# Rope stage of the second projection: two-bank rotary products with a three-plane cos/sin table, and one odd-half sum moved from VectorE to GpSimd

A Trainium2 kernel in raw Bass, reviewed for correctness before it was run.

## The reference

~~~python
import numpy as np
import jax
import jax.numpy as jnp
def _softmax(x, axis=-1):
    return jax.nn.softmax(x, axis=axis)
def _gelu(x):
    return jax.nn.gelu(x, approximate=True)
def _silu(x):
    return jax.nn.silu(x)
def _sigmoid(x):
    return jax.nn.sigmoid(x)
def _layernorm(x, axis=-1, eps=1e-05):
    m = jnp.mean(x, axis=axis, keepdims=True)
    v = jnp.var(x, axis=axis, keepdims=True)
    return (x - m) / jnp.sqrt(v + eps)
def _scatter_add(tgt, idx, src, axis=0):
    return tgt.at[idx].add(src)
def _segment_sum(src, seg, n):
    return jax.ops.segment_sum(src, seg, n)
kernel_name = 'mk_hybrid_d1_jaxref_r4_0144c8'
def setup_inputs(seed: int=0):
    np.random.seed(seed)
    _w = jnp.asarray
    def _L0_attn_a_setup():
        import jax, jax.numpy as jnp
        import numpy as np
        D_MODEL = 256
        N_HEADS = 16
        SEQ_LEN = 512
        BATCH = 4
        D_HEAD = D_MODEL // N_HEADS
        key = jax.random.key(seed)
        ks = jax.random.split(key, 5)
        s = 1.0 / np.sqrt(D_MODEL)
        x = jax.random.normal(ks[0], (BATCH, SEQ_LEN, D_MODEL), dtype=jnp.float32)
        W_qkv = jax.random.uniform(ks[1], (3 * D_MODEL, D_MODEL), jnp.float32, -s, s)
        b_qkv = jax.random.uniform(ks[2], (3 * D_MODEL,), jnp.float32, -s, s)
        W_o = jax.random.uniform(ks[3], (D_MODEL, D_MODEL), jnp.float32, -s, s)
        b_o = jax.random.uniform(ks[4], (D_MODEL,), jnp.float32, -s, s)
        return {'x': x, 'W_qkv': W_qkv, 'b_qkv': b_qkv, 'W_o': W_o, 'b_o': b_o}
    _L0_attn_a_in = _L0_attn_a_setup()
    def _L0_attn_b_setup():
        import jax, jax.numpy as jnp
        import numpy as np
        D_MODEL = 256
        NUM_HEADS = 16
        LOCAL_WINDOW = 128
        GLOBAL_STRIDE = 64
        B, T = (4, 512)
        def _rope_tables(T, d_head, base=10000.0):
            half = d_head // 2
            pos = jnp.arange(T, dtype=jnp.float32)[:, None]
            inv_freq = 1.0 / base ** (jnp.arange(half, dtype=jnp.float32) / half)
            ang = pos * inv_freq[None, :]
            return (jnp.cos(ang), jnp.sin(ang))
        def _rope_apply(x, cos_h, sin_h):
            xe = x[..., 0::2]
            xo = x[..., 1::2]
            re = xe * cos_h - xo * sin_h
            ro = xe * sin_h + xo * cos_h
            return jnp.stack([re, ro], axis=-1).reshape(x.shape)
        key = jax.random.key(seed)
        k1, k2, k3 = jax.random.split(key, 3)
        x = jax.random.normal(k1, (B, T, D_MODEL), dtype=jnp.float32)
        W_qkv = jax.random.normal(k2, (D_MODEL, 3 * D_MODEL), dtype=jnp.float32) * D_MODEL ** (-0.5)
        W_out = jax.random.normal(k3, (D_MODEL, D_MODEL), dtype=jnp.float32) * D_MODEL ** (-0.5)
        b_out = jnp.zeros((D_MODEL,), dtype=jnp.float32)
        return {'x': x, 'W_qkv': W_qkv, 'W_out': W_out, 'b_out': b_out}
    _L0_attn_b_in = _L0_attn_b_setup()
    def _L0_ffn_setup():
        import jax, jax.numpy as jnp
        import numpy as np
        BLOCK = 16
        _GRID = jnp.array([0.0, 0.5, 1.0, 1.5, 2.0, 3.0, 4.0, 6.0], dtype=jnp.float32)
        _MID = jnp.array([0.25, 0.75, 1.25, 1.75, 2.5, 3.5, 5.0], dtype=jnp.float32)
        def fp4_quant_dequant(x):
            shape = x.shape
            xb = x.reshape(shape[:-1] + (shape[-1] // BLOCK, BLOCK))
            scale = jnp.max(jnp.abs(xb), axis=-1, keepdims=True) / 6.0
            scale = jnp.maximum(scale, jnp.float32(1e-12))
            xn = xb / scale
            idx = jnp.searchsorted(_MID, jnp.abs(xn))
            q = _GRID[idx] * jnp.sign(xn) * scale
            return q.reshape(shape)
        def fp4_linear(x, w):
            xq = fp4_quant_dequant(x)
            wq = fp4_quant_dequant(w)
            return jnp.einsum('bsk,nk->bsn', xq, wq)
        key = jax.random.key(seed)
        k1, k2, k3, k4 = jax.random.split(key, 4)
        H, I = (256, 704)
        x = jax.random.normal(k1, (4, 1024, H), dtype=jnp.float32)
        w_gate = jax.random.normal(k2, (I, H), dtype=jnp.float32) * 0.02
        w_up = jax.random.normal(k3, (I, H), dtype=jnp.float32) * 0.02
        w_down = jax.random.normal(k4, (H, I), dtype=jnp.float32) * 0.02
        return {'x': x, 'w_gate': w_gate, 'w_up': w_up, 'w_down': w_down}
    _L0_ffn_in = _L0_ffn_setup()
    _d = {'L0_attn_a_x': _L0_attn_a_in['x'], 'L0_attn_a_W_qkv': _L0_attn_a_in['W_qkv'], 'L0_attn_a_b_qkv': _L0_attn_a_in['b_qkv'], 'L0_attn_a_W_o': _L0_attn_a_in['W_o'], 'L0_attn_a_b_o': _L0_attn_a_in['b_o'], 'L0_attn_b_W_qkv': _L0_attn_b_in['W_qkv'], 'L0_attn_b_W_out': _L0_attn_b_in['W_out'], 'L0_attn_b_b_out': _L0_attn_b_in['b_out'], 'L0_ffn_w_gate': _L0_ffn_in['w_gate'], 'L0_ffn_w_up': _L0_ffn_in['w_up'], 'L0_ffn_w_down': _L0_ffn_in['w_down']}
    _x0 = _d['L0_attn_a_x']
    _d['L0_attn_a_x'] = jax.random.normal(jax.random.fold_in(jax.random.key(seed), 1), (8, 1024, 256), dtype=_x0.dtype)
    del _x0
    return _d
def reference(L0_attn_a_x, L0_attn_a_W_qkv, L0_attn_a_b_qkv, L0_attn_a_W_o, L0_attn_a_b_o, L0_attn_b_W_qkv, L0_attn_b_W_out, L0_attn_b_b_out, L0_ffn_w_gate, L0_ffn_w_up, L0_ffn_w_down):
    def _L0_attn_a_ref(x, W_qkv, b_qkv, W_o, b_o):
        import jax, jax.numpy as jnp
        import numpy as np
        D_MODEL = 256
        N_HEADS = 16
        SEQ_LEN = 512
        BATCH = 4
        D_HEAD = D_MODEL // N_HEADS
        b, t, d = x.shape
        qkv = x @ W_qkv.T + b_qkv
        qkv = qkv.reshape(b, t, 3, N_HEADS, D_HEAD)
        Q, K, V = jnp.moveaxis(qkv, 2, 0)
        Q = Q.transpose(0, 2, 1, 3)
        K = K.transpose(0, 2, 1, 3)
        V = V.transpose(0, 2, 1, 3)
        scores = jnp.einsum('bhqd,bhkd->bhqk', Q, K) / np.sqrt(D_HEAD)
        causal = jnp.triu(jnp.full((t, t), -jnp.inf, dtype=scores.dtype), k=1)
        attn = jax.nn.softmax(scores + causal, axis=-1)
        O = jnp.einsum('bhqk,bhkd->bhqd', attn, V)
        O = O.transpose(0, 2, 1, 3).reshape(b, t, d)
        return O @ W_o.T + b_o
    def _L0_attn_b_ref(x, W_qkv, W_out, b_out):
        import jax, jax.numpy as jnp
        import numpy as np
        D_MODEL = 256
        NUM_HEADS = 16
        LOCAL_WINDOW = 128
        GLOBAL_STRIDE = 64
        B, T = (4, 512)
        def _rope_tables(T, d_head, base=10000.0):
            half = d_head // 2
            pos = jnp.arange(T, dtype=jnp.float32)[:, None]
            inv_freq = 1.0 / base ** (jnp.arange(half, dtype=jnp.float32) / half)
            ang = pos * inv_freq[None, :]
            return (jnp.cos(ang), jnp.sin(ang))
        def _rope_apply(x, cos_h, sin_h):
            xe = x[..., 0::2]
            xo = x[..., 1::2]
            re = xe * cos_h - xo * sin_h
            ro = xe * sin_h + xo * cos_h
            return jnp.stack([re, ro], axis=-1).reshape(x.shape)
        Bx, Tx, C = x.shape
        H = NUM_HEADS
        dh = C // H
        qkv = x @ W_qkv
        qkv = qkv.reshape(Bx, Tx, 3, H, dh)
        q, k, v = (qkv[:, :, 0], qkv[:, :, 1], qkv[:, :, 2])
        q = jnp.transpose(q, (0, 2, 1, 3))
        k = jnp.transpose(k, (0, 2, 1, 3))
        v = jnp.transpose(v, (0, 2, 1, 3))
        cos_h, sin_h = _rope_tables(Tx, dh)
        q = _rope_apply(q, cos_h, sin_h)
        k = _rope_apply(k, cos_h, sin_h)
        scores = jnp.einsum('bhtd,bhkd->bhtk', q, k) / jnp.sqrt(jnp.float32(dh))
        lw = min(LOCAL_WINDOW, Tx)
        gs = max(1, GLOBAL_STRIDE)
        q_idx = jnp.arange(Tx)
        k_idx = jnp.arange(Tx)
        rel = k_idx[None, :] - q_idx[:, None]
        local_ok = (rel <= 0) & (rel >= -(lw - 1))
        key_global = (k_idx % gs == 0)[None, :]
        query_is_global = (q_idx % gs == 0)[:, None]
        allowed = (local_ok | key_global | query_is_global) & (rel <= 0)
        allowed = allowed[None, None, :, :]
        scores = jnp.where(allowed, scores, jnp.float32(-1000000000.0))
        w = jax.nn.softmax(scores, axis=-1)
        out = jnp.einsum('bhtk,bhkd->bhtd', w, v)
        out = jnp.transpose(out, (0, 2, 1, 3)).reshape(Bx, Tx, C)
        return out @ W_out + b_out
    def _L0_ffn_ref(x, w_gate, w_up, w_down):
        import jax, jax.numpy as jnp
        import numpy as np
        BLOCK = 16
        _GRID = jnp.array([0.0, 0.5, 1.0, 1.5, 2.0, 3.0, 4.0, 6.0], dtype=jnp.float32)
        _MID = jnp.array([0.25, 0.75, 1.25, 1.75, 2.5, 3.5, 5.0], dtype=jnp.float32)
        def fp4_quant_dequant(x):
            shape = x.shape
            xb = x.reshape(shape[:-1] + (shape[-1] // BLOCK, BLOCK))
            scale = jnp.max(jnp.abs(xb), axis=-1, keepdims=True) / 6.0
            scale = jnp.maximum(scale, jnp.float32(1e-12))
            xn = xb / scale
            idx = jnp.searchsorted(_MID, jnp.abs(xn))
            q = _GRID[idx] * jnp.sign(xn) * scale
            return q.reshape(shape)
        def fp4_linear(x, w):
            xq = fp4_quant_dequant(x)
            wq = fp4_quant_dequant(w)
            return jnp.einsum('bsk,nk->bsn', xq, wq)
        gate = fp4_linear(x, w_gate)
        y = fp4_linear(x, w_up)
        h = jax.nn.silu(gate) * y
        return fp4_linear(h, w_down)
    x = L0_attn_a_x
    x = x + _L0_attn_a_ref(_layernorm(x, axis=-1), L0_attn_a_W_qkv, L0_attn_a_b_qkv, L0_attn_a_W_o, L0_attn_a_b_o)
    x = x + _L0_ffn_ref(_layernorm(x, axis=-1), L0_ffn_w_gate, L0_ffn_w_up, L0_ffn_w_down)
    x = x + _L0_attn_b_ref(_layernorm(x, axis=-1), L0_attn_b_W_qkv, L0_attn_b_W_out, L0_attn_b_b_out)
    x = x + _L0_ffn_ref(_layernorm(x, axis=-1), L0_ffn_w_gate, L0_ffn_w_up, L0_ffn_w_down)
    return x
_drawn_inputs = setup_inputs
def setup_inputs(seed=0):
    import zlib
    import numpy as np
    out = dict(_drawn_inputs(seed))
    spreads = {'L0_attn_b_b_out': (0.0, 0.1)}
    factors = {}
    for name, (base, spread) in spreads.items():
        noise = np.random.default_rng([zlib.crc32(name.encode()), seed]).standard_normal(out[name].shape)
        drawn = base * np.exp(spread * noise) if base else spread * noise
        out[name] = jnp.asarray(drawn.astype(out[name].dtype))
    for name, factor in factors.items():
        out[name] = (out[name] * factor).astype(out[name].dtype)
    return out
~~~

## The kernel before

This version passed the check below.

Parts that the change does not touch are left out, as marked.

~~~python
from contextlib import ExitStack
import numpy as np
import concourse.bass as bass
from concourse import mybir
F32 = mybir.dt.float32
BF16 = mybir.dt.bfloat16
ALU = mybir.AluOpType
ACT = mybir.ActivationFunctionType
AX = mybir.AxisListType
P = 128
BATCH, T, D = 8, 1024, 256
H, DH = 16, 16
F = 704
BLK = 16
TOK = BATCH * T
NT = TOK // P
DC = D // P
QT = T // P
HQ = 4
NG = H // HQ
NQ = BATCH * NG
EPS = 1e-5
SCALE = DH ** -0.5
NEG = -1e30
WINDOW, STRIDE = 128, 64
F_CHUNKS = [(0, 128), (128, 128), (256, 128), (384, 128), (512, 96), (608, 96)]
WROWS = 88
Q_PART = [0, 0, 1, 1, 0, 2]
K_PART = [0, 1, 0, 1, 2, 0]
NP6 = len(Q_PART)
KROWS = NP6 * DH
UP = float(2 ** 22)
TIE_DOWN = 1.0 - 2.0 ** -23
class Tile:
    def __init__(self, pair, u):
        self.t = pair * 2 + u
        self.half = pair
        self.p = u
def pipeline(eng, count, last_lag, step):
# ... lines 40 to 45 left out
    for s in range(head):
        step(fixed(s))
    with eng.Fori(head // 2, count // 2) as pair:
        for u in range(2):
            step(lambda lag, u=u: Tile(pair + (u - lag) // 2, (u - lag) % 2))
    for s in range(count, count + last_lag):
        step(fixed(s))
# ... lines 53 to 62 left out
class Core:
    def __init__(self, nc, ctx):
        self.nc, self.ctx, self.named = nc, ctx, {}
    def sb(self, name, shape, dt=F32):
        return self.ctx.enter_context(self.nc.sbuf_tensor(name, shape, dt))
    def sem(self, name):
        if name not in self.named:
            self.named[name] = self.ctx.enter_context(self.nc.semaphore(name))
        return self.named[name]
    def zero_semaphores(self):
# ... lines 73 to 79 left out
        with self.nc.Block() as block:
            @block.gpsimd
            def _(pool):
                for first, end in runs:
# ... lines 84 to 90 left out
def weight_stage(nc, core, bank, const_loads, w_gate, w_up, w_down, ident, wgT, wuT, wdT, bo_sb, brow, pick):
    with ExitStack() as mem:
        def sb(name, shape, dt=F32):
            return mem.enter_context(nc.sbuf_tensor(name, shape, dt))
# ... lines 95 to 103 left out
        quantised = {k: core.sem(f"w_quantised_{k}") for k in "gud"}
        turned = core.sem("w_turned")
        copied = core.sem("w_copied")
        cleared = core.sem("w_rows_cleared")
# ... lines 108 to 118 left out
        with nc.Block() as block:
# ... lines 120 to 128 left out
            def _(act):
# ... lines 130 to 132 left out
                for i, (k, c0, cw, dst) in enumerate(turns):
                    act.wait_ge(turned, i + 1)
                    src = bank[0:cw, i % 8, 0:rows[k]]
                    nc.scalar.activation(dst, src, ACT.Copy).then_inc(copied, 1)
            def scaled_back(eng, k):
                eng.tensor_tensor(blocks(w[k][:, :]), blocks(v2[k][:, :]), spread(s22[k][:, :]),
                                  ALU.mult).then_inc(quantised[k], 1)
            @block.gpsimd
            def _(pool):
                for row in brow:
                    nc.gpsimd.memset(row[:, :], 0.0).then_inc(cleared, 1)
                nc.gpsimd.memset(pick[:, :], 0.0).then_inc(cleared, 1)
                pool.wait_ge(cleared, 3)
                for j in range(3):
                    nc.gpsimd.memset(pick[32 * j:32 * j + 1, :], 1.0).then_inc(cleared, 1)
                pool.wait_ge(cleared, 6)
                for k in "gu":
                    pool.wait_ge(steps[k], 6)
                    scaled_back(nc.gpsimd, k)
            @block.vector
            def _(dve):
                def scale(k):
# ... lines 155 to 157 left out
                    dve.wait_ge(steps[k], 1)
                    nc.vector.tensor_scalar(s22[k][:, :], amax[k][:, :], UP / 6.0, 1e-12 * UP, ALU.mult,
                                            ALU.max).then_inc(steps[k], 1)
                    dve.wait_ge(steps[k], 2)
                    nc.vector.reciprocal(rinv[k][:, :], s22[k][:, :]).then_inc(steps[k], 1)
                    dve.wait_ge(steps[k], 3)
                    nc.vector.scalar_tensor_tensor(blocks(v2[k][:, :]), blocks(w[k][:, :]), TIE_DOWN,
                                                   spread(rinv[k][:, :]), ALU.mult, ALU.mult).then_inc(steps[k], 1)
                def round_to_grid(k):
                    dve.wait_ge(mag_made, "gud".index(k) + 1)
                    nc.vector.scalar_tensor_tensor(sum_[k][:, :], mag[k][:, :], 1.0, v2[k][:, :], ALU.max,
                                                   ALU.add).then_inc(steps[k], 1)
                    dve.wait_ge(steps[k], 5)
                    nc.vector.scalar_tensor_tensor(v2[k][:, :], mag[k][:, :], 1.0, sum_[k][:, :], ALU.max,
# ... lines 172 to 196 left out
            def _(pe):
                pe.wait_ge(consts, 16 * len(const_loads))
                for i, (k, c0, cw, dst) in enumerate(turns):
# ... lines 200 to 203 left out
                    nc.tensor.transpose(bank[0:cw, i % 8, 0:r], w[k][:, c0:c0 + cw],
                                        ident[0:r, 0:r]).then_inc(turned, 1)
def in_line(count, last_lag, step):
    for s in range(count + last_lag):
        step(lambda lag, s=s: Tile((s - lag) // 2, (s - lag) % 2) if 0 <= s - lag < count else None)
def project_stage(nc, core, bank, name, x_dram, w_sb, bias_col, bias_v, rope_dram, ident, parts_dram, v_dram):
    A4, W, NCH = 4, 4 * P, 4
    NU = TOK // W
    rope = rope_dram is not None
    with ExitStack() as mem:
        def sb(nm, shape, dt=F32, n=2):
            return [mem.enter_context(nc.sbuf_tensor(f"{name}_{nm}{i}", shape, dt)) for i in range(n)]
        xin, xn = sb("xin", [P, A4, D]), sb("xn", [P, A4, D])
        st, mv = sb("st", [P, A4, 6]), sb("mv", [P, A4, 2])
        var, rstd, shift = sb("var", [P, A4]), sb("rstd", [P, A4]), sb("shift", [P, A4])
        half = sb("mhalf", [P, A4], n=1)[0]
        xT = sb("xT", [P, DC, A4, P])
        vs = sb("vs", [P, NG, A4, HQ * DH])
        part = [sb(f"part{j}_", [P, NCH, W], BF16) for j in range(3)]
        rest = sb("rest", [P, NCH, W])
        if rope:
            tab = sb("tab", [P, 2, T], n=1)[0]
            turned = sb("turned", [P, NCH, W])
            prod = sb("prod", [P, 2, 4, W], n=1)[0]
        ps_xT = bank[:, 0:2, :].rearrange("p c (a t) -> p c a t", t=P)
        ps_qk = bank[:, 2:6, :]
        ps_v = bank[:, 6:8, :].rearrange("p b (a n) -> p (b a) n", a=2)
        s = {k: core.sem(f"{name[0]}_{k}") for k in (
            "const_ready", "tab_loaded", "stats_steps", "var_ready", "rstd_ready", "shift_ready", "xn_ready",
            "xT_turned", "xT_copied", "qk_done", "v_done", "prod_ready", "even_ready", "odd_ready",
            "part0_ready", "rest_ready", "part1_ready", "part2_ready", "v_ready")}
        x_loaded, v_stored = core.sems(f"{name[0]}_x_loaded"), core.sems(f"{name[0]}_v_stored")
        part_stored = [core.sems(f"{name[0]}_part{j}_stored") for j in range(3)]
        LOAD, NORM, TURN, MUL, CUT, STORE = 0, 1, 2, 3, 4 if rope else 3, 4
        x_v = x_dram.rearrange("(u a p) d -> u p a d", a=A4, p=P)
        v_v = v_dram.rearrange("b g p (c a) n -> b c p g a n", a=A4)
        if rope:
            parts_v = parts_dram.rearrange("j (q p e) (u t) -> j u q p e t", p=P, e=2, t=W)
        else:
            parts_v = parts_dram.rearrange("j (q e p) (u t) -> j u q p e t", p=P, e=2, t=W)
        with nc.Block() as block:
            @block.sync
            def _(sp):
                if rope:
                    sp.dma_start(tab[:, :, :], rope_dram.rearrange("p (w t) -> p w t", w=2)).then_inc(s["tab_loaded"], 16)
                def step(at):
                    if (k := at(LOAD)):
                        need(sp, s["xn_ready"], k.t - 1)
                        sp.dma_start(xin[k.p][:, :, :], x_v[k.t]).then_inc(x_loaded[k.p], 16)
                    if (k := at(STORE)):
                        sp.wait_ge(s["v_ready"], k.t + 1)
                        sp.dma_start(v_v[k.t // 2, k.t % 2], vs[k.p][:, :, :, :]).then_inc(v_stored[k.p], 16)
                        for q in range(2):
                            for j in range(3):
                                sp.wait_ge(s[f"part{j}_ready"], k.t * NCH + 2 * q + 2)
                                sp.dma_start(parts_v[j, k.t, q],
                                             part[j][k.p][:, 2 * q:2 * q + 2, :]).then_inc(part_stored[j][k.p], 16)
                in_line(NU, STORE, step)
                for q in range(2):
                    sp.wait_ge(v_stored[q], 16 * (NU // 2))
                    for j in range(3):
                        sp.wait_ge(part_stored[j][q], 32 * (NU // 2))
            @block.gpsimd
            def _(pool):
                nc.gpsimd.memset(half[:, :], -0.5).then_inc(s["const_ready"], 1)
                pool.wait_ge(s["const_ready"], 1)
                def last_part(c, i):
                    pool.wait_ge(s["part1_ready"], c.t * NCH + i + 1)
                    if i == 0:
                        need(pool, part_stored[2][c.p], c.half * 32)
                    nc.gpsimd.tensor_tensor(part[2][c.p][:, i, :], rest[c.p][:, i, :], part[1][c.p][:, i, :],
                                            ALU.subtract).then_inc(s["part2_ready"], 1)
                def even(m, i):
                    pool.wait_ge(s["prod_ready"], m.t * 4 + 2 * i + 1)
                    need(pool, s["rest_ready"], (m.t - 2) * NCH + 2 * i + 1)
                    nc.gpsimd.tensor_tensor(turned[m.p][:, 2 * i, :], prod[:, i, 0, :], prod[:, i, 1, :],
                                            ALU.subtract).then_inc(s["even_ready"], 1)
                def step(at):
                    k, m, c = at(NORM), at(MUL), at(CUT)
                    if k:
                        pool.wait_ge(s["var_ready"], k.t + 1)
                        nc.gpsimd.tensor_tensor(rstd[k.p][:, :], var[k.p][:, :], half[:, :],
                                                ALU.pow).then_inc(s["rstd_ready"], 1)
                    if c:
                        for i in range(2 if rope else 4):
                            last_part(c, i)
                    if rope and m:
                        even(m, 0)
                    if rope and c:
                        for i in (2, 3):
                            last_part(c, i)
                    if rope and m:
                        even(m, 1)
                in_line(NU, STORE, step)
            @block.vector
            def _(dve):
                def stats(k):
                    dve.wait_ge(x_loaded[k.p], (k.half + 1) * 16)
                    for a in range(A4):
                        nc.vector.bn_stats(st[k.p][:, a, :], xin[k.p][:, a, :]).then_inc(s["stats_steps"], 1)
                    for a in range(A4):
                        dve.wait_ge(s["stats_steps"], k.t * 2 * A4 + a + 1)
                        nc.vector.bn_aggr(mv[k.p][:, a, :], st[k.p][:, a, :]).then_inc(s["stats_steps"], 1)
                    dve.wait_ge(s["stats_steps"], (k.t + 1) * 2 * A4)
                    nc.vector.tensor_scalar(var[k.p][:, :], mv[k.p][:, :, 1], EPS, None,
                                            ALU.add).then_inc(s["var_ready"], 1)
                def make_shift(k):
                    dve.wait_ge(s["rstd_ready"], k.t + 1)
                    nc.vector.scalar_tensor_tensor(shift[k.p][:, :], mv[k.p][:, :, 0], -1.0, rstd[k.p][:, :],
                                                   ALU.mult, ALU.mult).then_inc(s["shift_ready"], 1)
                def cut(c, i):
                    dve.wait_ge(s["part0_ready"], c.t * NCH + i + 1)
                    need(dve, s["part2_ready"], (c.t - 2) * NCH + i + 1)
                    if rope:
                        nc.vector.tensor_tensor(rest[c.p][:, i, :], turned[c.p][:, i, :], part[0][c.p][:, i, :],
                                                ALU.subtract).then_inc(s["rest_ready"], 1)
                    else:
                        nc.vector.scalar_tensor_tensor(rest[c.p][:, i, :], ps_qk[:, i, :], bias_col[:, i:i + 1],
                                                       part[0][c.p][:, i, :], ALU.add,
                                                       ALU.subtract).then_inc(s["rest_ready"], 1)
                def products(m, i):
                    dve.wait_ge(s["qk_done"], m.t * NCH + 2 * i + 2)
                    need(dve, s["even_ready"], (m.t - 1) * 2 + i + 1)
                    need(dve, s["odd_ready"], (m.t - 1) * 2 + i + 1)
                    cos, sin = (tab[:, w, m.p * W:(m.p + 1) * W] for w in range(2))
                    nc.vector.tensor_tensor(prod[:, i, 0, :], ps_qk[:, 2 * i, :], cos, ALU.mult)
                    nc.vector.tensor_tensor(prod[:, i, 1, :], ps_qk[:, 2 * i + 1, :], sin,
                                            ALU.mult).then_inc(s["prod_ready"], 1)
                    nc.vector.tensor_tensor(prod[:, i, 2, :], ps_qk[:, 2 * i, :], sin, ALU.mult)
                    nc.vector.tensor_tensor(prod[:, i, 3, :], ps_qk[:, 2 * i + 1, :], cos,
                                            ALU.mult).then_inc(s["prod_ready"], 1)
                def odd(m, i):
                    dve.wait_ge(s["prod_ready"], m.t * 4 + 2 * i + 2)
                    need(dve, s["part0_ready"], (m.t - 2) * NCH + 2 * i + 2)
                    nc.vector.tensor_tensor(turned[m.p][:, 2 * i + 1, :], prod[:, i, 2, :], prod[:, i, 3, :],
                                            ALU.add).then_inc(s["odd_ready"], 1)
                def add_bias(m):
                    dve.wait_ge(s["v_done"], m.t + 1)
                    need(dve, v_stored[m.p], m.half * 16)
                    nc.vector.tensor_tensor(
                        vs[m.p][:, :, :, :].rearrange("p g a n -> p a g n"), ps_v.rearrange("p a (g n) -> p a g n", g=NG),
                        bias_v[:, :].rearrange("p (g n) -> p g n", g=NG).unsqueeze(1).to_broadcast(
                            [P, A4, NG, HQ * DH]), ALU.add).then_inc(s["v_ready"], 1)
                def step(at):
                    k, m, c, done = at(NORM), at(MUL), at(CUT), at(STORE)
                    if not rope:
                        if done:
                            add_bias(done)
                        if k:
# ... lines 353 to 357 left out
                        if c:
                            for i in range(1, NCH):
                                cut(c, i)
                        return
                    if k:
                        stats(k)
                    if c:
                        cut(c, 0)
                        cut(c, 1)
                    if k:
                        make_shift(k)
                    if m:
                        products(m, 0)
                        odd(m, 0)
                    if c:
                        cut(c, 2)
                        cut(c, 3)
                    if m:
                        products(m, 1)
                        odd(m, 1)
                if rope:
                    dve.wait_ge(s["tab_loaded"], 16)
                in_line(NU, STORE, step)
            @block.scalar
            def _(act):
                def first_part(c, i):
                    if i == 0:
                        need(act, part_stored[0][c.p], c.half * 32)
                    if rope:
                        act.wait_ge(s[("even_ready", "odd_ready")[i % 2]], c.t * 2 + i // 2 + 1)
                        nc.scalar.activation(part[0][c.p][:, i, :], turned[c.p][:, i, :],
                                             ACT.Copy).then_inc(s["part0_ready"], 1)
                    else:
                        act.wait_ge(s["qk_done"], c.t * NCH + i + 1)
                        nc.scalar.activation(part[0][c.p][:, i, :], ps_qk[:, i, :], ACT.Identity,
                                             bias=bias_col[:, i:i + 1]).then_inc(s["part0_ready"], 1)
                def next_part(c, i):
                    act.wait_ge(s["rest_ready"], c.t * NCH + i + 1)
                    if i == 0:
                        need(act, part_stored[1][c.p], c.half * 32)
# ... lines 398 to 407 left out
                def step(at):
                    k, t, c, done = at(NORM), at(TURN), at(CUT), at(STORE)
                    if rope and done:
                        act.wait_ge(s["v_done"], done.t + 1)
                        need(act, v_stored[done.p], done.half * 16)
                        nc.scalar.activation(vs[done.p][:, :, :, :].rearrange("p g a n -> p a g n"),
                                             ps_v.rearrange("p a (g n) -> p a g n", g=NG), ACT.Copy).then_inc(s["v_ready"], 1)
                    if c:
                        first_part(c, 0)
                        if rope:
                            first_part(c, 1)
                            next_part(c, 0)
# ... lines 420 to 427 left out
                    if k:
                        for a in range(A4):
                            normalise(k, a)
                    if c and not rope:
                        first_part(c, 3)
                    if c and not rope:
                        next_part(c, 2)
                    if t:
                        act.wait_ge(s["xT_turned"], t.t + 1)
                        need(act, s["v_done"], t.t - 1)
                        nc.scalar.activation(xT[t.p][:, :, :, :], ps_xT, ACT.Copy).then_inc(s["xT_copied"], 1)
                    if c and rope:
                        next_part(c, 2)
                    if c:
# ... lines 442 to 444 left out
            def _(pe):
                def step(at):
                    m, t = at(MUL), at(TURN)
                    if m:
                        pe.wait_ge(s["xT_copied"], m.t + 1)
                        for i in range(NCH):
                            if rope:
                                need(pe, s["prod_ready"], (m.t - 1) * 4 + 2 * (i // 2) + 2)
                            else:
                                need(pe, s["rest_ready"], (m.t - 1) * NCH + i + 1)
                            for c in range(DC):
                                ins = nc.tensor.matmul(ps_qk[:, i, :], w_sb[:, c, i * P:(i + 1) * P],
                                                       xT[m.p][:, c, :, :].rearrange("p a t -> p (a t)"),
                                                       start=(c == 0), stop=(c == DC - 1))
# ... lines 459 to 494 left out
MAX_UNITS = max_units()
EXP_UNITS = exp_units()
LAST_EXP = {kc: max(i for i, u in enumerate(EXP_UNITS) if u[0:2] == kc) for kc in {u[0:2] for u in EXP_UNITS}}
PV_UNITS = sorted(LAST_EXP)
HALF_DONE = [PV_UNITS.index((3, 0)), PV_UNITS.index((7, 1))]
N_PV = len(PV_UNITS)
PROBS = 5
RING = 4
DENSE_BANKS = {"e": 3, "m": 3}
def plan(tasks, hop, banks):
# ... lines 505 to 512 left out
    for key, task in tasks.items():
        free[task[0]], order[task[0]] = 0.0, []
        open_.setdefault(task[0], set())
        if not task[2]:
            open_[task[0]].add(key)
    made, taken = {line: [] for line in banks}, {line: [] for line in banks}
    def from_when(key):
# ... lines 520 to 528 left out
    for _ in range(len(tasks)):
# ... lines 530 to 539 left out
        for u in users[key]:
            waiting[u] -= 1
            ready[u] = max(ready[u], end + (0 if tasks[u][0] == eng else hop))
            if not waiting[u]:
                open_[tasks[u][0]].add(u)
    return order, {line: {key: i for i, key in enumerate(keys)} for line, keys in made.items()}
def prob_user(n, k):
# ... lines 547 to 584 left out
DENSE_PLAN, DENSE_SEQ = plan(dense_tasks(), 250, DENSE_BANKS)
def attend_stage(nc, core, bank, name, parts_dram, v_dram, o_dram, rden_dram, ident, ident_b, mask):
    with ExitStack() as mem:
        def sb(nm, shape, dt=F32, n=2):
            return [mem.enter_context(nc.sbuf_tensor(f"{name}_{nm}{i}", shape, dt)) for i in range(n)]
# ... lines 590 to 616 left out
        with nc.Block() as block:
            @block.sync
            def _(sp):
# ... lines 620 to 667 left out
                for q in range(2):
                    sp.wait_ge(o_stored[q], 16 * (NQ // 2))
            @block.gpsimd
            def _(pool):
                for r in range(RING):
                    nc.gpsimd.memset(ks[r][KROWS:P, :, :], 1.0).then_inc(s["ones_set"], 1)
                pool.wait_ge(s["ones_set"], RING)
                for r in range(2):
                    nc.gpsimd.memset(vq[r][:, :, DH:2 * DH, :], 1.0).then_inc(s["ones_set"], 1)
                pool.wait_ge(s["ones_set"], RING + 2)
                def clear(n, k):
                    pool.wait_ge(s["e_taken"], after("e", "exp", n, LAST_EXP[k, k // 4]))
                    d = prob[k % PROBS][:, :, 0:P]
                    nc.gpsimd.affine_select(out=d, in_=d, compare_op=ALU.is_ge, fill=0.0, base=0,
                                            pattern=[[0, HQ], [1, P]], channel_multiplier=-1
                                            ).then_inc(s["diag_cleared"], 1)
# ... lines 684 to 799 left out
NGLOB = T // STRIDE
ROWS32 = T // 32
SPAN = 32 + WINDOW
V_RING = 3
SPARSE_BANKS = {"e": 3, "m": 3}
FAR_COLS = [(P, 4 * P), (4 * P, T)]
K_FIXED, Q_FIXED, G_FIXED = 20, 17, 19
K_FAR, K_GLOB = KROWS + 20, KROWS + 19
NEAR = [(q, h) for q in range(QT) for h in range(HQ)]
NEAR_UNITS = [NEAR[i:i + 3] for i in range(0, len(NEAR), 3)]
N_NEAR = len(NEAR_UNITS)
# ... lines 811 to 859 left out
PLAN, SEQ = plan(sparse_tasks(), 400, SPARSE_BANKS)
def attend_sparse_stage(nc, core, bank, name, parts_dram, v_dram, o_dram, rden_dram, ident, ident_b,
                        masks_dram, own_dram, kfix_dram, qfix_dram, gfix_dram):
    with ExitStack() as mem:
        def sb(nm, shape, dt=F32, n=2):
            return [mem.enter_context(nc.sbuf_tensor(f"{name}_{nm}{i}", shape, dt)) for i in range(n)]
# ... lines 866 to 904 left out
        N_MASKS, N_GLOBALS, N_ONES = 3, 3, 4
# ... lines 906 to 909 left out
        with nc.Block() as block:
# ... lines 911 to 975 left out
            def _(pool):
                for r in range(2):
                    nc.gpsimd.memset(vq[r][:, :, :, DH:2 * DH], 1.0).then_inc(s["ones_set"], 1)
                    nc.gpsimd.memset(og[r][:, :], 0.0).then_inc(s["ones_set"], 1)
                pool.wait_ge(s["globals_loaded"], 16 * N_GLOBALS)
                for r in range(2):
                    nc.gpsimd.tensor_copy(vd[r][:, :, :], own[:, :, :]).then_inc(s["vd_set"], 1)
                pool.wait_ge(s["vd_set"], 2)
                def copy_qg(n, _):
# ... lines 985 to 989 left out
                def make_vd(n, _):
# ... lines 991 to 993 left out
                    nc.gpsimd.tensor_tensor(vd[n % 2][:, :, 0:DH], vt[n % V_RING][:, :, :], own[:, :, 0:DH],
                                            ALU.mult).then_inc(s["vd_made"], 1)
                def copy_vq(n, _):
                    pool.wait_ge(v_loaded[n % V_RING], v_uses(n))
                    if n >= 2:
                        pool.wait_ge(s["pv_done"], (n - 1) * QT)
                        pool.wait_ge(s["m_made"], after("m", "og", n - 2, 0))
                    nc.gpsimd.tensor_copy(vq[n % 2][:, :, :, 0:DH], vs[n % V_RING][:, :, :, :]).then_inc(s["vq_made"], 1)
                def clear(n, k):
                    pool.wait_ge(s["e_taken"], after("e", "exp", n, 2 * k + 3))
# ... lines 1004 to 1016 left out
            def _(dve):
# ... lines 1018 to 1049 left out
                def global_maxima(n, c):
# ... lines 1051 to 1054 left out
                    if c == 1:
# ... lines 1056 to 1059 left out
                        nc.vector.tensor_scalar(gneg[p][:, :], gmin[p][:, :], SCALE, None,
                                                ALU.mult).then_inc(s["g_max"], 1)
                def take_og(n, _):
                    dve.wait_ge(s["m_made"], after("m", "og", n, 0))
# ... lines 1064 to 1254 left out
def sparse_masks():
# ... lines 1256 to 1267 left out
    gfix = np.vstack([none, np.tile(np.arange(32)[None, :] == 2 * a, HQ)])
    return masks, own, kfix, qfix, gfix
def feed_stage(nc, core, bank, name, o_dram, rden_dram, x_dram, x1_dram, out_dram, wo_sb, brow, pick, ident,
               wgT, wuT, wdT):
    with ExitStack() as mem:
        def sb(nm, shape, dt=F32, n=2):
            return [mem.enter_context(nc.sbuf_tensor(f"{name}_{nm}{i}", shape, dt)) for i in range(n)]
        NBX, NBH = D // BLK, F // BLK
# ... lines 1276 to 1311 left out
        with nc.Block() as block:
            @block.sync
            def _(sp):
# ... lines 1315 to 1341 left out
                for p in range(2):
                    sp.wait_ge(x2_stored[p], 16 * (NT // 2))
            @block.gpsimd
            def _(pool):
                nc.gpsimd.memset(mhalf[:, :], -0.5).then_inc(s["const_ready"], 1)
                pool.wait_ge(s["const_ready"], 1)
                def scaled_back(kind, dst, k):
                    pool.wait_ge(s[f"{kind}_scaled"], k.t * 2 + 2)
                    need(pool, s[f"{kind}q_turned"], k.t - 1)
                    nc.gpsimd.tensor_tensor(blocks(dst), blocks(q[kind, "v2"][:, :]), spread(q[kind, "s22"][:, :]),
                                            ALU.mult).then_inc(s[f"{kind}q_ready"], 1)
                def step(at):
                    if (k := at(TURN_X)):
                        scaled_back("x", xq[k.p][:, :], k)
                    if (k := at(PROJ)):
                        pool.wait_ge(s["var_ready"], k.t + 1)
                        nc.gpsimd.tensor_tensor(rstd[k.p][:, :], var[k.p][:, :], mhalf[:, :],
                                                ALU.pow).then_inc(s["rstd_ready"], 1)
                    if (k := at(QUANT_H)):
# ... lines 1361 to 1363 left out
            def _(dve):
# ... lines 1365 to 1369 left out
                def block_scale(kind, t):
                    dve.wait_ge(s[f"{kind}_steps"], t * 4 + 1)
                    need(dve, s[f"{kind}q_ready"], t)
                    nc.vector.tensor_scalar(b(kind, "s22"), b(kind, "amax"), UP / 6.0, 1e-12 * UP, ALU.mult,
                                            ALU.max).then_inc(s[f"{kind}_steps"], 1)
                def block_rinv(kind, t):
                    dve.wait_ge(s[f"{kind}_steps"], t * 4 + 2)
                    nc.vector.reciprocal(b(kind, "rinv"), b(kind, "s22")).then_inc(s[f"{kind}_steps"], 1)
                def block_value(kind, src, t):
                    dve.wait_ge(s[f"{kind}_steps"], t * 4 + 3)
                    nc.vector.scalar_tensor_tensor(blocks(b(kind, "v2")), blocks(src), TIE_DOWN,
                                                   spread(b(kind, "rinv")), ALU.mult,
                                                   ALU.mult).then_inc(s[f"{kind}_scaled"], 1)
                def round_up(kind, t):
                    dve.wait_ge(s[f"{kind}_mag"], t + 1)
                    nc.vector.scalar_tensor_tensor(b(kind, "sum"), b(kind, "mag"), 1.0, b(kind, "v2"), ALU.max,
                                                   ALU.add).then_inc(s[f"{kind}_steps"], 1)
                def round_off(kind, t):
                    dve.wait_ge(s[f"{kind}_steps"], t * 4 + 4)
                    nc.vector.scalar_tensor_tensor(b(kind, "v2"), b(kind, "mag"), 1.0, b(kind, "sum"), ALU.max,
                                                   ALU.subtract, reverse1=True).then_inc(s[f"{kind}_scaled"], 1)
                def step(at):
# ... lines 1392 to 1395 left out
                    if y:
# ... lines 1397 to 1399 left out
                        nc.vector.tensor_tensor(x2[y.p][:, :], ps_y, x1_back[y.p][:, :],
                                                ALU.add).then_inc(s["x2_ready"], 1)
                    if hh:
                        dve.wait_ge(s["silu_ready"], hh.t + 1)
                        dve.wait_ge(s["up_done"], hh.t + 1)
                        nc.vector.tensor_tensor(h[:, :].rearrange("p (b n) -> p b n", b=2), ps_u,
                                                gate[hh.p][:, :].rearrange("p (b n) -> p b n", b=2),
                                                ALU.mult).then_inc(s["h_ready"], 1)
                        dve.wait_ge(s["h_ready"], hh.t + 1)
                        block_amax("h", h[:, :])
                    if z:
                        round_up("x", z.t)
                    if o:
                        dve.wait_ge(o_loaded[o.p], (o.half + 1) * 16 * 2 * DC)
                        need(dve, s["proj_done"], o.t - 1)
                        nc.vector.tensor_tensor(onT[o.p][:, :, :], onum[o.p][:, :, :], rden[o.p][:, :, :],
                                                ALU.mult).then_inc(s["on_ready"], 1)
                    if z:
                        round_off("x", z.t)
                    if j:
# ... lines 1420 to 1422 left out
                        nc.vector.tensor_tensor(x1[j.p][:, :], ps_y, xin[j.p][:, :],
                                                ALU.add).then_inc(s["x1_ready"], 1)
                        dve.wait_ge(s["x1_ready"], j.t + 1)
                        nc.vector.bn_stats(st[j.p][:, :], x1[j.p][:, :]).then_inc(s["norm_steps"], 1)
# ... lines 1427 to 1429 left out
                    if j:
                        nc.vector.bn_aggr(mv[j.p][:, :], st[j.p][:, :]).then_inc(s["norm_steps"], 1)
                        dve.wait_ge(s["norm_steps"], j.t * 2 + 2)
                        nc.vector.tensor_scalar(var[j.p][:, :], mv[j.p][:, 1:2], EPS, None,
                                                ALU.add).then_inc(s["var_ready"], 1)
                    if hh:
                        block_rinv("h", hh.t)
# ... lines 1437 to 1443 left out
                    if j:
                        dve.wait_ge(s["rstd_ready"], j.t + 1)
                        nc.vector.scalar_tensor_tensor(shift[j.p][:, :], mv[j.p][:, 0:1], -1.0, rstd[j.p][:, :],
                                                       ALU.mult, ALU.mult).then_inc(s["shift_ready"], 1)
                    if x:
                        block_rinv("x", x.t)
# ... lines 1450 to 1539 left out
def build(nc, x, A_w, A_b, A_bcol, A_wo, A_bo, B_w, B_wo, B_bo, w_gate, w_up, w_down, ident_d, identb_d, mask_d,
          rope_d, smasks_d, own_d, kfix_d, qfix_d, gfix_d, out):
    def dram(name, shape, dt=F32):
        return nc.dram_tensor(name, shape, dt).ap()
# ... lines 1544 to 1550 left out
    with ExitStack() as ctx:
        core = Core(nc, ctx)
        bank = ctx.enter_context(nc.psum_tensor("bank", [P, 8, 512], F32))
# ... lines 1554 to 1573 left out
                core.zero_semaphores()
            project_stage(nc, core, bank, f"p{nm}", src, w_sb[i], b_col if i == 0 else None,
                          b_v if i == 0 else None, None if i == 0 else rope_d, ident, parts[i], v[i])
            if i == 0:
                attend_stage(nc, core, bank, f"a{nm}", parts[i], v[i], o[i], rden[i], ident, ident_b, mask_sb)
            else:
                attend_sparse_stage(nc, core, bank, f"a{nm}", parts[i], v[i], o[i], rden[i], ident, ident_b,
                                    smasks_d, own_d, kfix_d, qfix_d, gfix_d)
            feed_stage(nc, core, bank, f"f{nm}", o[i], rden[i], src, x1[i], dst, wo_sb[i], brow[i], pick,
                       ident, wgT, wuT, wdT)
def constants():
    r = np.arange(P)
    seen = r[None, :] <= r[:, None]
    mask = np.where(seen, 0.0, NEG)
    half = DH // 2
    inv_freq = (1.0 / 10000.0 ** (np.arange(half, dtype=np.float32) / half)).astype(np.float32)
    ang = np.arange(T, dtype=np.float32)[:, None] * inv_freq[None, :]
    pair = np.tile(np.arange(half), P // half)
    rope = np.concatenate([np.cos(ang).T[pair], np.sin(ang).T[pair]], axis=1).astype(np.float32)
    return np.eye(P, dtype=np.float32), mask, rope
def kernel(**inputs):
    import ml_dtypes
    import concourse.bacc as bacc
    from concourse.bass_utils import run_bass_kernel_spmd
    nc = bacc.Bacc("TRN2", target_bir_lowering=False, num_devices=1)
    a = {k: np.asarray(v) for k, v in inputs.items()}
    ident, mask, rope = constants()
    smasks, own, kfix, qfix, gfix = sparse_masks()
    def heads_inside(w):
        qk, v = w[..., :2 * D], w[..., 2 * D:]
        v = v.reshape(v.shape[:-1] + (NG, HQ, DH)).swapaxes(-1, -2).reshape(v.shape)
        return np.ascontiguousarray(np.concatenate([qk, v], axis=-1))
    def pairs_apart(w):
        qk = w[:, :2 * D].reshape(D, 2, D // 2, 2).swapaxes(-1, -2).reshape(D, 2 * D)
        return np.ascontiguousarray(np.concatenate([qk, w[:, 2 * D:]], axis=-1))
    arrays = {
        "x": a["L0_attn_a_x"], "A_w": heads_inside(a["L0_attn_a_W_qkv"].T), "A_b": heads_inside(a["L0_attn_a_b_qkv"]),
        "A_bcol": np.ascontiguousarray(heads_inside(a["L0_attn_a_b_qkv"])[:2 * D].reshape(4, P).T),
        "A_wo": np.ascontiguousarray(a["L0_attn_a_W_o"].T), "A_bo": a["L0_attn_a_b_o"],
        "B_w": pairs_apart(a["L0_attn_b_W_qkv"]), "B_wo": a["L0_attn_b_W_out"], "B_bo": a["L0_attn_b_b_out"],
        "w_gate": a["L0_ffn_w_gate"], "w_up": a["L0_ffn_w_up"], "w_down": a["L0_ffn_w_down"],
        "ident_d": ident, "identb_d": ident.astype(ml_dtypes.bfloat16),
        "mask_d": mask.astype(ml_dtypes.bfloat16), "rope_d": rope,
        "smasks_d": smasks.astype(ml_dtypes.bfloat16), "own_d": own,
        "kfix_d": kfix.astype(ml_dtypes.bfloat16), "qfix_d": qfix.astype(ml_dtypes.bfloat16),
        "gfix_d": gfix.astype(ml_dtypes.bfloat16),
    }
    args = {n: nc.dram_tensor(n, v.shape, mybir.dt.from_np(v.dtype), kind="ExternalInput").ap()
            for n, v in arrays.items()}
    args["out"] = nc.dram_tensor("out", a["L0_attn_a_x"].shape, F32, kind="ExternalOutput").ap()
# ... lines 1624 to 1627 left out
~~~

## The change

The change lightens VectorE in the rotary projection. The table becomes cos, sin, cos, so one `tensor_tensor` over two PSUM banks makes two products and four instructions per pair of chunks become two per pair index with the same `prod_ready` counts. The second odd sum of each unit moves to GpSimd as `last_odd`, which adds the last two products into `turned[...][:, 3, :]`. It waits for VectorE's first odd sum so that `odd_ready` keeps counting in order.

~~~diff
--- before.py
+++ after.py
@@ -221,9 +221,9 @@
         vs = sb("vs", [P, NG, A4, HQ * DH])
         part = [sb(f"part{j}_", [P, NCH, W], BF16) for j in range(3)]
         rest = sb("rest", [P, NCH, W])
         if rope:
-            tab = sb("tab", [P, 2, T], n=1)[0]
+            tab = sb("tab", [P, 3, T], n=1)[0]
             turned = sb("turned", [P, NCH, W])
             prod = sb("prod", [P, 2, 4, W], n=1)[0]
         ps_xT = bank[:, 0:2, :].rearrange("p c (a t) -> p c a t", t=P)
         ps_qk = bank[:, 2:6, :]
@@ -244,9 +244,9 @@
         with nc.Block() as block:
             @block.sync
             def _(sp):
                 if rope:
-                    sp.dma_start(tab[:, :, :], rope_dram.rearrange("p (w t) -> p w t", w=2)).then_inc(s["tab_loaded"], 16)
+                    sp.dma_start(tab[:, :, :], rope_dram.rearrange("p (w t) -> p w t", w=3)).then_inc(s["tab_loaded"], 16)
                 def step(at):
                     if (k := at(LOAD)):
                         need(sp, s["xn_ready"], k.t - 1)
                         sp.dma_start(xin[k.p][:, :, :], x_v[k.t]).then_inc(x_loaded[k.p], 16)
@@ -277,8 +277,14 @@
                     pool.wait_ge(s["prod_ready"], m.t * 4 + 2 * i + 1)
                     need(pool, s["rest_ready"], (m.t - 2) * NCH + 2 * i + 1)
                     nc.gpsimd.tensor_tensor(turned[m.p][:, 2 * i, :], prod[:, i, 0, :], prod[:, i, 1, :],
                                             ALU.subtract).then_inc(s["even_ready"], 1)
+                def last_odd(m):
+                    pool.wait_ge(s["prod_ready"], m.t * 4 + 4)
+                    need(pool, s["rest_ready"], (m.t - 2) * NCH + 4)
+                    pool.wait_ge(s["odd_ready"], m.t * 2 + 1)
+                    nc.gpsimd.tensor_tensor(turned[m.p][:, 3, :], prod[:, 1, 2, :], prod[:, 1, 3, :],
+                                            ALU.add).then_inc(s["odd_ready"], 1)
                 def step(at):
                     k, m, c = at(NORM), at(MUL), at(CUT)
                     if k:
                         pool.wait_ge(s["var_ready"], k.t + 1)
@@ -293,8 +299,9 @@
                         for i in (2, 3):
                             last_part(c, i)
                     if rope and m:
                         even(m, 1)
+                        last_odd(m)
                 in_line(NU, STORE, step)
             @block.vector
             def _(dve):
                 def stats(k):
@@ -324,15 +331,13 @@
                 def products(m, i):
                     dve.wait_ge(s["qk_done"], m.t * NCH + 2 * i + 2)
                     need(dve, s["even_ready"], (m.t - 1) * 2 + i + 1)
                     need(dve, s["odd_ready"], (m.t - 1) * 2 + i + 1)
-                    cos, sin = (tab[:, w, m.p * W:(m.p + 1) * W] for w in range(2))
-                    nc.vector.tensor_tensor(prod[:, i, 0, :], ps_qk[:, 2 * i, :], cos, ALU.mult)
-                    nc.vector.tensor_tensor(prod[:, i, 1, :], ps_qk[:, 2 * i + 1, :], sin,
-                                            ALU.mult).then_inc(s["prod_ready"], 1)
-                    nc.vector.tensor_tensor(prod[:, i, 2, :], ps_qk[:, 2 * i, :], sin, ALU.mult)
-                    nc.vector.tensor_tensor(prod[:, i, 3, :], ps_qk[:, 2 * i + 1, :], cos,
-                                            ALU.mult).then_inc(s["prod_ready"], 1)
+                    src = ps_qk[:, 2 * i:2 * i + 2, :]
+                    for j in range(2):
+                        nc.vector.tensor_tensor(prod[:, i, 2 * j:2 * j + 2, :], src,
+                                                tab[:, j:j + 2, m.p * W:(m.p + 1) * W],
+                                                ALU.mult).then_inc(s["prod_ready"], 1)
                 def odd(m, i):
                     dve.wait_ge(s["prod_ready"], m.t * 4 + 2 * i + 2)
                     need(dve, s["part0_ready"], (m.t - 2) * NCH + 2 * i + 2)
                     nc.vector.tensor_tensor(turned[m.p][:, 2 * i + 1, :], prod[:, i, 2, :], prod[:, i, 3, :],
@@ -373,9 +378,8 @@
                         cut(c, 2)
                         cut(c, 3)
                     if m:
                         products(m, 1)
-                        odd(m, 1)
                 if rope:
                     dve.wait_ge(s["tab_loaded"], 16)
                 in_line(NU, STORE, step)
             @block.scalar
@@ -1588,9 +1592,10 @@
     half = DH // 2
     inv_freq = (1.0 / 10000.0 ** (np.arange(half, dtype=np.float32) / half)).astype(np.float32)
     ang = np.arange(T, dtype=np.float32)[:, None] * inv_freq[None, :]
     pair = np.tile(np.arange(half), P // half)
-    rope = np.concatenate([np.cos(ang).T[pair], np.sin(ang).T[pair]], axis=1).astype(np.float32)
+    cos, sin = np.cos(ang).T[pair], np.sin(ang).T[pair]
+    rope = np.concatenate([cos, sin, cos], axis=1).astype(np.float32)
     return np.eye(P, dtype=np.float32), mask, rope
 def kernel(**inputs):
     import ml_dtypes
     import concourse.bacc as bacc
~~~

## The check

The check is the build for the chip, then a run in the instruction-level simulator with its race detector on. The run must end, and the outputs must be finite and agree with the reference within bounds. The ways it can end:

A. it passes
B. a data race: two accesses to the same memory (SBUF, PSUM or DRAM) that nothing orders, a PSUM bank conflict among them
C. a semaphore race: a wait that different increments can meet, or an increment or clear that is not ordered with a wait and can change what the wait sees
D. deadlock or hang: instructions wait on each other for ever, whether the build finds the cycle, the simulator stops, or the run times out
E. NaN or inf turns up in an output or on the way
F. wrong values: finite, but they differ from the reference by more than the check allows
G. a read of memory that was never written or still holds another tile's data, or an access out of bounds
H. the build refuses the kernel: no space, an operand or instruction that the hardware rules do not allow, or a check of the builder such as low-precision accumulation
I. the chip stops the program with an error

## The review, before the run

**Table and products, safe.** `rope` is now [P, 3T], `tab` is [P, 3, T], and the DMA splits with `w=3`. For j=0 the planes are cos, sin. For j=1 they are sin, cos. These are the same four products in the same `prod` slots.

The source spans two PSUM banks in one VectorE read, as `add_bias` already does on banks 6 and 7. There is one PSUM input and one SBUF input. The table grows by 4 KiB per partition, and the stage's own buffers total about 116 KiB, so space is fine.

**`prod_ready`, safe.** There are still two increments per `products` call and four per unit. PE's wait `(m.t - 1) * 4 + 2 * (i // 2) + 2` still means that both banks have been read. VectorE waits for `qk_done` at 2i+2 before reading either bank.

**`last_odd` inputs and target, safe.** It waits for `prod_ready` at 4m+4. Reuse of `turned` is guarded by `rest_ready` at 4(m-2)+4, which follows both ACT's read and `cut`'s read.

**Deadlock, none found.** `last_odd(m)` needs VectorE's `odd(m,0)` and `products(m,1)`. Of GpSimd's sums, those need none later than the previous unit's.

**`odd_ready`, the least trusted place.** It now has two incrementing engines: VectorE in `odd(m,0)` and GpSimd in `last_odd(m)`. The intended order is 2m+1 from VectorE, then 2m+2 from GpSimd.

The wait `pool.wait_ge(s["odd_ready"], m.t * 2 + 1)` orders one direction. The other direction requires `odd(m+1,0)` to come after `last_odd(m)`. `products(m+1,0)` waits for `qk_done`, and for `even_ready` and `odd_ready` only at 2m+1. `odd(m+1,0)` itself waits for `prod_ready` and an old `part0_ready`. None of these covers `last_odd(m)`.

In most steps an accidental edge closes the gap. GpSimd's `pow` for `k` at step s follows `last_odd` of step s-1 in its queue. VectorE's `make_shift(k)` waits on `rstd_ready` before `products(m,0)`.

That edge exists only while `k` exists. With NU = 16, NORM lag 1 and MUL lag 3, `k` runs over steps 1 to 16 and `m` over steps 3 to 18. Steps 17 and 18 have no `make_shift`.

**Step 17 (m=14, c=13).** These are VectorE's waits before `odd(14,0)`:
- `cut(13,0)` and `cut(13,1)` need `part0_ready` 53 and 54, which rest on `even(13,0)` and `odd(13,0)`.
- Their `part2_ready` waits reach only unit 11.
- `products(14,0)` needs `even_ready` 27, which is `even(13,0)`, and `odd_ready` 27, which is VectorE's own.
- `qk_done` rests on `xT_copied` and on `prod_ready` from unit 13.

GpSimd's `even(13,1)` and `last_odd(13)` may still be pending. Increment 28 can then come from `last_odd(13)` or from `odd(14,0)`. Step 18 repeats this with `odd(15,0)` and `last_odd(14)`.

**Waits that are fooled:**
- ACT's `first_part(13,3)` waits for `odd_ready` 28. If VectorE supplied it, ACT reads `turned[1][:, 3, :]` before GpSimd writes it.
- `products(14,1)` also waits for 28, to protect `prod[:, 1, 2:4, :]`, which `last_odd(13)` reads. By then VectorE has contributed 15 itself, so 13 from GpSimd suffice, and `last_odd(13)` is the fourteenth.

Before the change VectorE made every `odd_ready` increment in program order, so this could not arise. With no statistics work in the tail, VectorE reaches `odd(14,0)` sooner, so the order is not safe by timing either. The race detector should report the two unordered increments against the wait. The data race on `turned` and `prod` is the consequence and could be reported instead.

**Numerics.** The products and sums are the same fp32 operations, so nothing changes when the order holds.

Chances: A 0.15, B 0.17, C 0.60, D 0.02, E 0.01, F 0.02, G 0.01, H 0.02, I 0.00.

Forecast: C

## The result

The version failed with a semaphore race.

~~~text
SemaphoreRace: DVE (I-33511) increments semaphore 128:p_odd_ready from 28 to 29 and is not ordered after Activation (I-33982)'s wait for it >= 28, which can be met by Pool (I-32851) (incremented it to 28) and also by this update: on hardware the wait may pass after either.
~~~

## The repair

A later version passed the same check. Against the failing version:

~~~diff
--- before.py
+++ after.py
@@ -224,19 +224,19 @@
         if rope:
             tab = sb("tab", [P, 3, T], n=1)[0]
             turned = sb("turned", [P, NCH, W])
             prod = sb("prod", [P, 2, 4, W], n=1)[0]
         ps_xT = bank[:, 0:2, :].rearrange("p c (a t) -> p c a t", t=P)
         ps_qk = bank[:, 2:6, :]
         ps_v = bank[:, 6:8, :].rearrange("p b (a n) -> p (b a) n", a=2)
         s = {k: core.sem(f"{name[0]}_{k}") for k in (
             "const_ready", "tab_loaded", "stats_steps", "var_ready", "rstd_ready", "shift_ready", "xn_ready",
-            "xT_turned", "xT_copied", "qk_done", "v_done", "prod_ready", "even_ready", "odd_ready",
+            "xT_turned", "xT_copied", "qk_done", "v_done", "prod_ready", "even_ready", "odd_ready", "last_odd_ready",
             "part0_ready", "rest_ready", "part1_ready", "part2_ready", "v_ready")}
         x_loaded, v_stored = core.sems(f"{name[0]}_x_loaded"), core.sems(f"{name[0]}_v_stored")
         part_stored = [core.sems(f"{name[0]}_part{j}_stored") for j in range(3)]
         LOAD, NORM, TURN, MUL, CUT, STORE = 0, 1, 2, 3, 4 if rope else 3, 4
         x_v = x_dram.rearrange("(u a p) d -> u p a d", a=A4, p=P)
         v_v = v_dram.rearrange("b g p (c a) n -> b c p g a n", a=A4)
         if rope:
             parts_v = parts_dram.rearrange("j (q p e) (u t) -> j u q p e t", p=P, e=2, t=W)
         else:
@@ -275,21 +275,20 @@
                                             ALU.subtract).then_inc(s["part2_ready"], 1)
                 def even(m, i):
                     pool.wait_ge(s["prod_ready"], m.t * 4 + 2 * i + 1)
                     need(pool, s["rest_ready"], (m.t - 2) * NCH + 2 * i + 1)
                     nc.gpsimd.tensor_tensor(turned[m.p][:, 2 * i, :], prod[:, i, 0, :], prod[:, i, 1, :],
                                             ALU.subtract).then_inc(s["even_ready"], 1)
                 def last_odd(m):
                     pool.wait_ge(s["prod_ready"], m.t * 4 + 4)
                     need(pool, s["rest_ready"], (m.t - 2) * NCH + 4)
-                    pool.wait_ge(s["odd_ready"], m.t * 2 + 1)
                     nc.gpsimd.tensor_tensor(turned[m.p][:, 3, :], prod[:, 1, 2, :], prod[:, 1, 3, :],
-                                            ALU.add).then_inc(s["odd_ready"], 1)
+                                            ALU.add).then_inc(s["last_odd_ready"], 1)
                 def step(at):
                     k, m, c = at(NORM), at(MUL), at(CUT)
                     if k:
                         pool.wait_ge(s["var_ready"], k.t + 1)
                         nc.gpsimd.tensor_tensor(rstd[k.p][:, :], var[k.p][:, :], half[:, :],
                                                 ALU.pow).then_inc(s["rstd_ready"], 1)
                     if c:
                         for i in range(2 if rope else 4):
                             last_part(c, i)
@@ -325,19 +324,19 @@
                         nc.vector.tensor_tensor(rest[c.p][:, i, :], turned[c.p][:, i, :], part[0][c.p][:, i, :],
                                                 ALU.subtract).then_inc(s["rest_ready"], 1)
                     else:
                         nc.vector.scalar_tensor_tensor(rest[c.p][:, i, :], ps_qk[:, i, :], bias_col[:, i:i + 1],
                                                        part[0][c.p][:, i, :], ALU.add,
                                                        ALU.subtract).then_inc(s["rest_ready"], 1)
                 def products(m, i):
                     dve.wait_ge(s["qk_done"], m.t * NCH + 2 * i + 2)
                     need(dve, s["even_ready"], (m.t - 1) * 2 + i + 1)
-                    need(dve, s["odd_ready"], (m.t - 1) * 2 + i + 1)
+                    need(dve, s[("odd_ready", "last_odd_ready")[i]], m.t)
                     src = ps_qk[:, 2 * i:2 * i + 2, :]
                     for j in range(2):
                         nc.vector.tensor_tensor(prod[:, i, 2 * j:2 * j + 2, :], src,
                                                 tab[:, j:j + 2, m.p * W:(m.p + 1) * W],
                                                 ALU.mult).then_inc(s["prod_ready"], 1)
                 def odd(m, i):
                     dve.wait_ge(s["prod_ready"], m.t * 4 + 2 * i + 2)
                     need(dve, s["part0_ready"], (m.t - 2) * NCH + 2 * i + 2)
                     nc.vector.tensor_tensor(turned[m.p][:, 2 * i + 1, :], prod[:, i, 2, :], prod[:, i, 3, :],
@@ -382,19 +381,22 @@
                 if rope:
                     dve.wait_ge(s["tab_loaded"], 16)
                 in_line(NU, STORE, step)
             @block.scalar
             def _(act):
                 def first_part(c, i):
                     if i == 0:
                         need(act, part_stored[0][c.p], c.half * 32)
                     if rope:
-                        act.wait_ge(s[("even_ready", "odd_ready")[i % 2]], c.t * 2 + i // 2 + 1)
+                        if i % 2:
+                            act.wait_ge(s[("odd_ready", "last_odd_ready")[i // 2]], c.t + 1)
+                        else:
+                            act.wait_ge(s["even_ready"], c.t * 2 + i // 2 + 1)
                         nc.scalar.activation(part[0][c.p][:, i, :], turned[c.p][:, i, :],
                                              ACT.Copy).then_inc(s["part0_ready"], 1)
                     else:
                         act.wait_ge(s["qk_done"], c.t * NCH + i + 1)
                         nc.scalar.activation(part[0][c.p][:, i, :], ps_qk[:, i, :], ACT.Identity,
                                              bias=bias_col[:, i:i + 1]).then_inc(s["part0_ready"], 1)
                 def next_part(c, i):
                     act.wait_ge(s["rest_ready"], c.t * NCH + i + 1)
                     if i == 0:
~~~

## Which parts matter

Each of these was run through the same check:

- only the part of the repair at lines 233 to 233 (from `"xT_turned", "xT_copied", "qk_done", "v_done", "prod_ready", "even_rea`) of the failing version: failed with a semaphore race, as before
- the repair without its part at lines 284 to 286 (from `pool.wait_ge(s["odd_ready"], m.t * 2 + 1)`) of the failing version: deadlocked ("DeadlockException: Deadlock detected! / simulate(): machine quiescent with 10 timeline(s) still parked — deadlock: /   core 0 I-32322: parked on SemWait { wait: SyncWait { sync_type: semaphore, id: 130, ant_name: Some("p_part0_ready"), wait_mode: sem_ge_imm, wait_value: Some(4), wait_reg: None }, receive_overhead_ns: 0 }")
- the repair without its part at lines 334 to 334 (from `need(dve, s["odd_ready"], (m.t - 1) * 2 + i + 1)`) of the failing version: deadlocked ("DeadlockException: Deadlock detected! / simulate(): machine quiescent with 41 timeline(s) still parked — deadlock: /   core 0 I-32340: parked on SemWait { wait: SyncWait { sync_type: semaphore, id: 132, ant_name: Some("p_part1_ready"), wait_mode: sem_ge_imm, wait_value: Some(8), wait_reg: None }, receive_overhead_ns: 0 }")
- the repair without its part at lines 391 to 391 (from `act.wait_ge(s[("even_ready", "odd_ready")[i % 2]], c.t * 2 + i // 2 + `) of the failing version: deadlocked ("DeadlockException: Deadlock detected! / simulate(): machine quiescent with 14 timeline(s) still parked — deadlock: /   core 0 I-32332: parked on SemWait { wait: SyncWait { sync_type: semaphore, id: 130, ant_name: Some("p_part0_ready"), wait_mode: sem_ge_imm, wait_value: Some(6), wait_reg: None }, receive_overhead_ns: 0 }")

## Why

**The fault.** The failing version gives `odd_ready` two incrementing engines. VectorE raises it in `odd(m, 0)`, and GpSimd raises it in `last_odd(m)` with `ALU.add).then_inc(s["odd_ready"], 1)`. The waits assume the order VectorE 2m+1, GpSimd 2m+2. `pool.wait_ge(s["odd_ready"], m.t * 2 + 1)` holds GpSimd behind VectorE within one unit. No wait on `odd_ready` holds `odd(m+1, 0)` behind `last_odd(m)`.

**The numbers.** ACT waits for `c.t * 2 + i // 2 + 1`. With i = 3, the value 28 belongs to unit 13. The increment that should meet it is `last_odd(13)`. The increment from 28 to 29 is VectorE's fifteenth, `odd(14, 0)`.

In VectorE's step, `odd(m, 0)` stands after `cut(c, 0)` and `cut(c, 1)` but before `cut(c, 2)` and `cut(c, 3)`. So `odd(14, 0)` waits for nothing that follows `first_part(13, 3)` or `last_odd(13)`. If it comes first, 15 VectorE and 13 GpSimd increments make 28, and ACT reads `turned[1][:, 3, :]` too early. This is the pair the message names.

**Why there.** While `make_shift(k)` exists, its `rstd_ready` wait follows GpSimd's `pow`, which stands after the previous step's `last_odd`. That orders the two increments by accident. NU is 8192 / 512 = 16 and NORM's lag is 1, so step 17 has no `k`. Its `m` is unit 14, which fits the reported value.

A second wait has the same weakness. `products(14, 1)` waits for 28 to protect the `prod` slots that `last_odd(13)` reads, although VectorE has already supplied 15. The message shown does not name this wait.

**The repair.** GpSimd gets its own semaphore, `last_odd_ready`. Each semaphore then has one incrementing engine in queue order, and each wait can be met only by its own producer. `products` needs `m.t` of the matching one, and ACT needs `c.t + 1`. This is a cure: both waiters, `first_part(c, 3)` and `products(m, 1)`, are now truly ordered after `last_odd`. The dropped GpSimd wait protected no data, since the sum neither reads nor writes what `odd(m, 0)` touches.

**The runs of parts.**
- The name at line 233 alone changes nothing: the semaphore race remains.
- Without lines 284 to 286, nothing raises `last_odd_ready`. ACT's `first_part(0, 3)` never passes, so `part0_ready` never reaches 4, as the tool reports.
- Without line 334, `products(2, 0)` needs `odd_ready` 3. Only `odd(2, 0)`, later in the same VectorE queue, would supply it. `cut(1, 2)` and `cut(1, 3)` also stand behind it, which fits the parked wait for `part1_ready` 8.
- Without line 391, ACT's `first_part(1, 1)` waits for `odd_ready` 3 from `odd(2, 0)`. In VectorE's step 5, `cut(1, 1)` stands before `odd(2, 0)` and waits for `part0_ready` 6 from `first_part(1, 1)`. Each waits for the other.

So the new increment and both changed waits are needed together. The three-plane table and the wider products stay in the passing version and have nothing to do with the fault.

**Not settled.** Keeping one semaphore and making VectorE wait for `odd_ready` 2m before `odd(m, 0)` should also order the increments (not run). No run shows the bad order actually happening. The parked deadlock lines name no engine, so the waiters are placed by their values.

## On a chip

It can do harm: if `odd(14, 0)` finishes before `last_odd(13)`, ACT can copy the older contents of `turned[1][:, 3, :]`, and the result can be silently wrong. This rests on the code, on the tool's words "on hardware the wait may pass after either", and on the Trainium skill's architecture overview, which says that engines run in parallel and synchronise only through semaphores. No chip run is shown, so how often the timing would allow it is unknown.

## The review in hindsight

The review chose C and named the semaphore, both incrementing engines, the unit and the value 28 that the tool then reported. The deciding step was to ask for both directions of order after seeing two incrementers: "The wait `pool.wait_ge(s["odd_ready"], m.t * 2 + 1)` orders one direction."

The second strong step was not to stop at the edge through `make_shift`. That edge covers most steps and could have been mistaken for a reason to expect a pass. The review counted when `k` ends, "Steps 17 and 18 have no `make_shift`", and listed VectorE's waits before `odd(14,0)` one by one.

It also separated the cause from its consequence, the data race on `turned` and `prod`, and split most of the remaining weight between B (0.17) and A (0.15). The runs show no flaw in its argument.

## What to carry to other kernels

When a change moves some of a semaphore's increments to another engine and its waits name partial counts, check that every increment is ordered against the next one in both directions; a total that adds up is not enough there. Look for edges that exist only while another pipeline stage still has work, and walk the last trips, where that stage has run out. Giving the moved compute increments a semaphore of their own was the cure here (DMA completions from one issuing engine are not in order, so this does not carry over to them), but the increment and every wait must be renumbered together: each partial version here deadlocked or kept the race.
